# A change to a kernel

A Trainium2 kernel in raw Bass. Each change is traced through the code before it is run; then its result is given, and at the end why.

## The inputs

From the reference program:

~~~python
kernel_name = 'mk_xattn_ffn_d1_seqx_r8_a7a450'
~~~

The reference program's inputs, by name, type and shape:

~~~text
x: float32 [16, 128, 256]
ctx_1024: float32 [16, 128, 128]
L0_xattn_Wq: float32 [256, 2048]
L0_xattn_Wk: float32 [128, 2048]
L0_xattn_Wv: float32 [128, 2048]
L0_xattn_Wo: float32 [2048, 256]
L0_xattn_gq: float32 [128]
L0_xattn_gk: float32 [128]
L0_ffn_w_gate: float32 [1024, 256]
L0_ffn_w_up: float32 [1024, 256]
L0_ffn_w_down: float32 [256, 1024]
L0_ffn_ln_weight: float32 [1024]
~~~

## The kernel

This version passes the check below. Parts that the changes do not touch are left out, as marked.

~~~python
from contextlib import ExitStack
import concourse.bass as bass
from concourse import mybir
from concourse.alu_op_type import AluOpType as ALU
F32 = mybir.dt.float32
F16 = mybir.dt.float16
ACT = mybir.ActivationFunctionType
AX_X = mybir.AxisListType.X
ABSMAX = bass.bass_isa.ReduceOp.absmax
RADD = bass.bass_isa.ReduceOp.add
P = 128
B, SQ, DM = 16, 128, 256
SKV, CD = 128, 128
H, D = 16, 128
INNER = H * D
FF = 1024
KT = DM // P
G, HG = 4, 4
GW = HG * D
NT = B * G
FJ = FF // P
ATT_EPS = 1e-5
LN_EPS = 1e-5
Q_EPS = 1e-5
RMS_EPS = 1e-6
TINY = 1e-15
ROUND = 12582912.0
TOP = 4096.0
H_SCALE = 256.0
Q_SHIFT = 2.0 ** -13
SQ_SHIFT = 2.0 ** -21
K_SCALE = 256.0
P_SCALE = 32768.0
O_SHIFT = 2.0 ** -12
AT_SSQ, AT_TK, AT_S, AT_TP, AT_O, AT_E = 1, 2, 3, 4, 5, 6
AT_T, AT_GU, AT_HT, AT_DN = 1, 2, 5, 6
FFN_AT = NT + AT_O - AT_GU
PREP_AT = NT - G
W_CHUNKS = 12
SLOTS = 4
def build_program(nc, x, ctx, ctxT, wq, wk, wvT, wo, gq, gk, wgT, wuT, wdT, lnw, out):
    stack = ExitStack()
    with stack:
        def sb(name, shape, dt=F32):
            return stack.enter_context(nc.sbuf_tensor(name, shape, dt))
        def pb(name, shape, dt=F32):
            return stack.enter_context(nc.psum_tensor(name, shape, dt))
        def sem(name):
            return stack.enter_context(nc.semaphore(name))
        xs = sb("xs", [P, B, DM])
        hT = sb("hT", [P, 2, KT, B * SQ], F16)
        wqs = sb("wqs", [P, 2, KT, INNER], F16)
        wks = sb("wks", [P, 2, INNER], F16)
        cTs = sb("cTs", [P, 2, B * SKV], F16)
        cs = sb("cs", [P, 2, B, CD], F16)
        As = sb("As", [P, 2, H, DM], F16)
# ... lines 57 to 61 left out
        c_f = raw[:, B * SKV:4096].rearrange("p (b n) -> p b n", b=B)
        A_raw = sb("A_raw", [P, H * DM])
        A_f = A_raw[:, :].rearrange("p (h n) -> p h n", h=H)
        wvo = sb("wvo", [P, 6144])
        wvT_f = wvo[:, 0:H * CD].rearrange("p (h c) -> p h c", h=H)
        wo_f = wvo[:, H * CD:6144].rearrange("p (h n) -> p h n", h=H)
        ident = sb("ident", [P, P], F16)
        ones = sb("ones", [P, 2], F16)
        gqk = sb("gqk", [P, 2])
        st6 = sb("st6", [P, B, 6])
        mv = sb("mv", [P, B, 2])
        rstd = sb("rstd", [P, B])
        negh = sb("negh", [P, 16])
        amax = sb("amax", [P, 4])
        wmax = sb("wmax", [P, W_CHUNKS])
        gmax = sb("gmax", [P, 4])
        scl = sb("scl", [P, 4])
        amaxA = sb("amaxA", [P, 1])
        gmaxA = sb("gmaxA", [P, 1])
        sclA = sb("sclA", [P, 1])
        gg = sb("gg", [P, 1])
        gcol = sb("gcol", [P, 1])
        epsq = sb("epsq", [P, 1])
        epsk = sb("epsk", [P, 1])
        mulq = sb("mulq", [P, 1])
        osc = sb("osc", [P, 1])
        tmp = sb("tmp", [P, 8])
        kjunk = sb("kjunk", [P, 2, GW], F16)
        kss = sb("kss", [P, 2, HG])
        kse = sb("kse", [P, 2, HG])
        rk = sb("rk", [P, 2, HG])
        kn = wvo[:, 1 * 2 * GW:2 * 2 * GW].rearrange("p (s n) -> p s n", s=2)
# ... lines 94 to 96 left out
        qsq = wvo[:, 2 * 2 * GW:3 * 2 * GW].rearrange("p (s n) -> p s n", s=2)
        qshl = sb("qshl", [P, 2, 2, GW], F16)
        qse = sb("qse", [P, 2, HG])
        rq = sb("rq", [P, 4, HG])
        smax = sb("smax", [P, 2, HG])
        nbias = sb("nbias", [P, 2, HG])
        pe = wvo[:, 3 * 2 * GW:4 * 2 * GW].rearrange("p (s n) -> p s n", s=2)
        psm = sb("psm", [P, 2, HG])
        rinv = sb("rinv", [P, 2, HG])
        pn = wvo[:, 4 * 2 * GW:5 * 2 * GW].rearrange("p (s n) -> p s n", s=2)
        phl = sb("phl", [P, 2, 2, GW], F16)
        pT = sb("pT", [P, 2, 2, GW], F16)
        hf = phl[:, 0, :, :].rearrange("p a n -> p (a n)").bitcast(F32).rearrange("p (s n) -> p s n", s=2)
        hs = phl[:, 1, :, :].rearrange("p s (a n) -> p s a n", a=2)
        ohl = sb("ohl", [P, 2, 2, GW], F16)
        KQ = pb("KQ", [P, 2 * GW])
        SO = pb("SO", [P, 2 * GW])
        KB, QB = KQ[:, 0:GW], KQ[:, GW:2 * GW]
        SB, OB = SO[:, 0:GW], SO[:, GW:2 * GW]
        TK = pb("TK", [P, 2 * GW], F16)
        TP = pb("TP", [P, 2 * GW], F16)
        EB = pb("EB", [P, 512])
        MB = pb("MB", [P, 512])
        A_banks = (SB, OB, EB[:, :], MB[:, :], KB, QB)
        x_in = [sem(f"x_in{i}") for i in range(4)]
        wq_in = sem("wq_in")
        wk_in = sem("wk_in")
        cT_in = sem("cT_in")
        c_in = sem("c_in")
        wvo_in = sem("wvo_in")
# ... lines 127 to 134 left out
        gmax_ok = sem("gmax_ok")
        scales_ok = sem("scales_ok")
        h_ok = sem("h_ok")
        hhi_ok = sem("hhi_ok")
        hlo_ok = sem("hlo_ok")
        hT_ps = sem("hT_ps")
        hT_ok = sem("hT_ok")
        w_hi = sem("w_hi")
        w_lo = sem("w_lo")
        A_ps = sem("A_ps")
        A_cp = sem("A_cp")
        Amax_ok = sem("Amax_ok")
        AgM_ok = sem("AgM_ok")
        Ascl_ok = sem("Ascl_ok")
        A_hi = sem("A_hi")
        A_lo = sem("A_lo")
        k_ps = sem("k_ps")
        ksq_ok = sem("ksq_ok")
# ... lines 153 to 202 left out
        def slots(ap, n):
            return ap.rearrange("p (s n) -> p s n", s=n)
# ... lines 205 to 247 left out
        block = stack.enter_context(nc.Block())
        def straight(step, lo, hi):
            for s in range(lo, hi):
                step(s // G, s % G)
        def steps(eng, step, ffn):
            straight(step, 0, 2 * G)
            with eng.Fori(2, B - 1) as b:
                for g in range(G):
                    step(b, g)
            straight(step, NT - G, FFN_AT)
            for s in range(G):
                step((FFN_AT + s) // G, (FFN_AT + s) % G)
                ffn(0, s)
            straight(ffn, G, 2 * G)
            with eng.Fori(2, B // G) as b:
                for g in range(G):
                    ffn(b, g)
            straight(ffn, B, B + AT_DN)
        def live(b, g, off, n=NT):
            return not isinstance(b, int) or 0 <= G * b + g - off < n
        def now(b, g):
            return G * b + g if isinstance(b, int) else -1
        def batch(b, g, off):
            return b + (g - off) // G
        def need(eng, s, b, g, off, back=0):
            k = g - off + 1 - back
            if isinstance(b, int):
                if G * b + k > 0:
                    eng.wait_ge(s, G * b + k)
            else:
                eng.wait_ge(s, b * G + k)
        def pairs(matmul, out, left, right, start, stop):
            for n, (i, j) in enumerate(((0, 0), (0, 1), (1, 0))):
                last = matmul(out, lhsT=left(i), rhs=right(j), start=start and n == 0, stop=stop and n == 2)
            return last
        def heads(ap):
            return ap.rearrange("p (h n) -> p h n", h=HG)
        def spread(ap, n):
            return ap.rearrange("p (h a) -> p h a", a=1).to_broadcast([P, HG, n])
        def part(n, c):
            return lambda i: (wks[:, i, c] if n == "k" else wqs[:, i, :, c])
        def group_cols(g):
            return slice(g * GW, (g + 1) * GW)
        splits = [(lambda i: cTs[:, i, 0:512], cT_f[:, 0:512], 1)]
        for g in range(G):
            splits.append((part("k", group_cols(g)), wk_f[:, group_cols(g)], 2))
            splits.append((part("q", group_cols(g)), wq_f[:, :, group_cols(g)], 0))
        splits.append((lambda i: cTs[:, i, 512:B * SKV], cT_f[:, 512:B * SKV], 1))
        splits.append((lambda i: cs[:, i, :, :], c_f[:, :, :], 1))
        SPLIT_AT = {-1: (0, 3), 0: (3, 5), 1: (5, 7), 2: (7, 9), 3: (9, 10), 4: (10, 11)}
        W_SPLIT, CT_SPLIT, C_SPLIT = 9, 10, 11
        ln_parts = (slice(0, B - 1), slice(B - 1, B))
        @block.sync
        def _(sp):
            for i in range(4):
                sp.dma_start(xs[:, 4 * i:4 * i + 4, :],
                             x[4 * i:4 * i + 4].rearrange("b p n -> p b n")).then_inc(x_in[i], 16)
            sp.dma_start(wk_f, wk).then_inc(wk_in, 16)
            sp.dma_start(wvT_f, wvT.rearrange("(h d) c -> d h c", d=D)).then_inc(wvo_in, 16)
            sp.dma_start(wo_f, wo.rearrange("(h d) n -> d h n", d=D)).then_inc(wvo_in, 16)
            sp.dma_start(c_f, ctx.rearrange("b p n -> p b n")).then_inc(c_in, 16)
            sp.wait_ge(w_lo, W_SPLIT)
            for c, n, w in ((0, KT, wgT), (2048, KT, wuT), (4096, FJ, wdT)):
                sp.dma_start(stage[:, c:c + 2048].rearrange("p (k n) -> p k n", k=n),
                             w.rearrange("(k p) n -> p k n", p=P)).then_inc(ffn_in, 16)
            sp.wait_ge(w_lo, C_SPLIT)
            sp.dma_start(lnr, lnw.to_broadcast([P, FF])).then_inc(lnr_in, 16)
            for t in range(B):
                sp.wait_ge(f_out, t + 1)
                sp.dma_start(out[t], fo[:, t % 2, :]).then_inc(stored[t % 2], 16)
            for i in range(2):
                sp.wait_ge(stored[i], 16 * B // 2)
        @block.gpsimd
        def _(pool):
            pool.memset(ident[:, :], 0.0).then_inc(pchain, 1)
            pool.memset(negh[:, :], -0.5).then_inc(consts, 1)
            pool.memset(ones[:, :], 1.0).then_inc(consts, 1)
            pool.memset(roundc[:, :], ROUND).then_inc(consts, 1)
            pool.wait_ge(pchain, 1)
            pool.affine_select(out=ident[:, :], in_=ident[:, :], compare_op=ALU.not_equal, fill=1.0,
                               base=0, pattern=[[-1, P]], channel_multiplier=1).then_inc(consts, 1)
            pool.wait_ge(consts, 4)
            pool.wait_ge(stats, 1)
            pool.tensor_tensor(rstd[:, :], rstd[:, :], negh[:, 0:B], ALU.pow).then_inc(rstd_ok, 1)
            for b in range(B):
                pool.wait_ge(hhi_ok, b + 1)
                pool.tensor_tensor(hs[:, b % 2, 1, :], hf[:, b % 2, :], hs[:, b % 2, 0, :],
                                   ALU.subtract).then_inc(hlo_ok, 1)
            pool.wait_ge(amax_ok, 1)
            pool.partition_all_reduce(gmax[:, :], amax[:, :], P, ABSMAX).then_inc(gmax_ok, 1)
            def step(b, g):
                if live(b, g, 2):
                    s = (g - 2) % 2
                    need(pool, qse_ok, b, g, 2)
                    need(pool, exp_ok, b, g, 2, 4)
                    pool.tensor_tensor(rq[:, (g - 2) % 4, :], qse[:, s, :], negh[:, 0:HG],
                                       ALU.pow).then_inc(rq_ok, 1)
                if live(b, g, 2):
                    s = (g - 2) % 2
                    need(pool, khi_ok, b, g, 2)
                    pool.tensor_tensor(khl[:, s, 1, :], kn[:, s, :], khl[:, s, 0, :],
                                       ALU.subtract).then_inc(klo_ok, 1)
                if now(b, g) == 2:
                    pool.wait_ge(Amax_ok, 1)
                    pool.partition_all_reduce(gmaxA[:, :], amaxA[:, :], P, ABSMAX).then_inc(AgM_ok, 1)
                if live(b, g, 4):
                    s = (g - 4) % 2
                    need(pool, phi_ok, b, g, 4)
                    need(pool, pT_ps, b, g, 4, 2)
                    pool.tensor_tensor(phl[:, s, 1, :], pn[:, s, :], phl[:, s, 0, :],
                                       ALU.subtract).then_inc(plo_ok, 1)
                if live(b, g, 0):
                    s = g % 2
                    need(pool, kse_ok, b, g, 0)
                    need(pool, kn_ok, b, g, 0, 2)
                    pool.tensor_tensor(rk[:, s, :], kse[:, s, :], negh[:, 0:HG],
                                       ALU.pow).then_inc(rk_ok, 1)
                if live(b, g, 0):
                    s = g % 2
                    need(pool, qsq_ok, b, g, 0)
                    need(pool, ssq_ps, b, g, 0, 2)
                    pool.tensor_tensor(qshl[:, s, 1, :], qsq[:, s, :], qshl[:, s, 0, :],
                                       ALU.subtract).then_inc(qslo_ok, 1)
                if now(b, g) == PREP_AT:
                    pool.wait_ge(wsum_ok, 3)
                    pool.partition_all_reduce(gsum[:, :], absum[:, :], P, RADD).then_inc(wgs_ok, 1)
            def ffn(b, g):
                for i, c in enumerate(ln_parts):
# ... lines 376 to 381 left out
                if live(b, g, 3, B):
# ... lines 383 to 388 left out
                    pool.tensor_tensor(hrr[:, r, :], hva[:, r, :], negh[:, 0:1],
                                       ALU.pow).then_inc(f_rr, 1)
            steps(pool, step, ffn)
        @block.scalar
        def _(act):
            act.dma_start(cT_f, ctxT).then_inc(cT_in, 16)
            act.dma_start(gqk[:, 0:1], gq).then_inc(g_in, 16)
            act.dma_start(gqk[:, 1:2], gk).then_inc(g_in, 16)
            act.dma_start(wq_f, wq.rearrange("(k p) n -> p k n", p=P)).then_inc(wq_in, 16)
            def copy_scaled(o, i, s):
                return act.activation(o, i, ACT.Copy, scale=s)
            def h_high(b):
                act.wait_ge(h_ok, b + 1)
                if b >= 2:
                    act.wait_ge(hT_ps, b - 1)
                act.copy(hs[:, b % 2, 0, :], hf[:, b % 2, :]).then_inc(hhi_ok, 1)
            def h_out(b):
                act.wait_ge(hT_ps, b + 1)
                bank = (TK, TP)[b % 2]
                act.copy(hT[:, :, :, b * SQ:(b + 1) * SQ],
                         bank[:, 0:512].rearrange("p (a k n) -> p a k n", a=2, k=KT)).then_inc(hT_ok, 1)
            for b in range(B):
                h_high(b)
                if b >= 1:
                    h_out(b - 1)
            h_out(B - 1)
            def wvo_out(lo, hi):
                for i in range(lo, hi):
                    act.wait_ge(A_ps, i + 1)
                    act.copy(A_f[:, 2 * i:2 * i + 2, :],
                             A_banks[i % 6].rearrange("p (h n) -> p h n", h=2)).then_inc(A_cp, 1)
            wvo_out(0, 2)
            act.wait_ge(scales_ok, 1)
            def split(at):
                for dst, src, n in splits[slice(*SPLIT_AT.get(at, (0, 0)))]:
                    if at == 4:
                        act.wait_ge(c_in, 16)
                    copy_scaled(dst(0), src, scl[:, n:n + 1]).then_inc(w_hi, 1)
            split(-1)
            wvo_out(2, 8)
            def step(b, g):
                split(now(b, g) if now(b, g) in range(5) else None)
                if now(b, g) == 4:
                    act.wait_ge(Ascl_ok, 1)
                    copy_scaled(As[:, 0, :, :], A_f, sclA[:, 0:1]).then_inc(A_hi, 1)
                if live(b, g, 0):
                    s = g % 2
                    need(act, q_ps, b, g, 0)
                    need(act, s_ps, b, g, 0, 4)
                    copy_scaled(qhl[:, g, 0, :], QB, gcol[:, 0:1])
                    need(act, qslo_ok, b, g, 0, 2)
                    act.activation(qsq[:, s, :], QB, ACT.Square, scale=SQ_SHIFT)
                    need(act, ssq_ps, b, g, 0, 2)
                    act.activation(qshl[:, s, 0, :], QB, ACT.Square, scale=SQ_SHIFT).then_inc(qsq_ok, 1)
                if live(b, g, 0):
                    s = g % 2
                    need(act, k_ps, b, g, 0)
                    need(act, kse_ok, b, g, 0, 2)
                    for h in range(HG):
                        c = slice(h * D, (h + 1) * D)
                        ins = act.activation(kjunk[:, s, c], KB[:, c], ACT.Square, accum_out=kss[:, s, h:h + 1])
                    ins.then_inc(ksq_ok, 1)
                if live(b, g, AT_O):
                    s = (g - AT_O) % 2
                    need(act, o_ps, b, g, AT_O)
                    need(act, e_ps, b, g, AT_O, 2)
                    act.activation(ohl[:, s, 0, :], OB, ACT.Copy, scale=O_SHIFT).then_inc(ohi_ok, 1)
                if live(b, g, 1):
                    s = (g - 1) % 2
                    need(act, kn_ok, b, g, 1)
                    need(act, kT_ps, b, g, 1, 2)
                    act.copy(khl[:, s, 0, :], kn[:, s, :]).then_inc(khi_ok, 1)
                if live(b, g, AT_S):
                    s = (g - AT_S) % 2
                    need(act, nb_ok, b, g, AT_S)
                    need(act, pn_ok, b, g, AT_S, 2)
                    for h in range(HG):
                        c = slice(h * SKV, (h + 1) * SKV)
                        ins = act.activation(pe[:, s, c], SB[:, c], ACT.Exp,
                                             scale=rq[:, (g - AT_S) % 4, h:h + 1],
                                             bias=nbias[:, s, h:h + 1], accum_out=psm[:, s, h:h + 1])
                    ins.then_inc(exp_ok, 1)
                if PREP_AT < now(b, g) <= PREP_AT + 6:
                    i = G * b + g - PREP_AT - 1
                    c = slice(i * 1024, (i + 1) * 1024)
                    act.wait_ge(wscl_ok, 1)
                    act.activation(stage[:, c], stage[:, c], ACT.Identity, scale=winv[:, i // 2:i // 2 + 1],
                                   bias=roundc[:, 0:1]).then_inc(wr_ok, 1)
            def ffn(b, g):
# ... lines 478 to 494 left out
                if live(b, g, AT_HT, B):
                    s = (g - AT_HT) % 2
                    need(act, f_hT_ps, b, g, AT_HT)
                    need(act, f_y, b, g, AT_HT, 2)
                    act.copy(hqT[:, s, :, :], TP[:, :].rearrange("p (j n) -> p j n", j=FJ)).then_inc(f_hT, 1)
                if live(b, g, 0, B):
                    s, r = g % 2, g % SLOTS
# ... lines 502 to 507 left out
        def _(dve):
            count = [0]
            def link(ins):
                count[0] += 1
                ins.then_inc(chain, 1)
                dve.wait_ge(chain, count[0])
# ... lines 514 to 518 left out
            for b in range(B):
                ins = dve.bn_aggr(mv[:, b, :], st6[:, b, :])
            link(ins)
            dve.tensor_scalar(rstd[:, :], mv[:, :, 1], LN_EPS, None, ALU.add).then_inc(stats, 1)
            dve.wait_ge(g_in, 32)
            link(dve.tensor_tensor(gg[:, :], gqk[:, 0:1], gqk[:, 1:2], ALU.mult))
            dve.tensor_reduce(amax[:, 3:4], gg[:, :], axis=AX_X, op=ALU.max, apply_absolute_value=True)
            dve.wait_ge(cT_in, 16)
            dve.tensor_reduce(amax[:, 1:2], cT_f, axis=AX_X, op=ALU.max, apply_absolute_value=True)
            dve.wait_ge(rstd_ok, 1)
            link(dve.tensor_scalar(rstd[:, :], rstd[:, :], H_SCALE, None, ALU.mult))
            for b in range(B):
                if b >= 2:
                    dve.wait_ge(hlo_ok, b - 1)
                dve.tensor_scalar(hf[:, b % 2, :], xs[:, b, :], mv[:, b, 0:1], rstd[:, b:b + 1],
                                  ALU.subtract, ALU.mult).then_inc(h_ok, 1)
                i = b - (B - W_CHUNKS)
                if i >= 0:
                    n = (8 + i) % W_CHUNKS
                    dve.wait_ge(*((wk_in, 16) if n >= 8 else (wq_in, 16)))
                    ins = dve.tensor_reduce(wmax[:, n:n + 1], stage[:, n * 512:(n + 1) * 512], axis=AX_X,
                                            op=ALU.max, apply_absolute_value=True)
            link(ins)
            dve.tensor_reduce(amax[:, 0:1], wmax[:, 0:8], axis=AX_X, op=ALU.max)
            dve.tensor_reduce(amax[:, 2:3], wmax[:, 8:12], axis=AX_X, op=ALU.max).then_inc(amax_ok, 1)
            dve.wait_ge(gmax_ok, 1)
            link(dve.tensor_scalar(tmp[:, 0:4], gmax[:, :], TINY, None, ALU.max))
            link(dve.reciprocal(tmp[:, 4:8], tmp[:, 0:4]))
            link(dve.tensor_scalar(scl[:, :], tmp[:, 4:8], TOP, None, ALU.mult))
            link(dve.tensor_scalar(epsk[:, :], scl[:, 1:2], scl[:, 2:3], None, ALU.mult))
            dve.tensor_scalar(epsq[:, :], scl[:, 0:1], scl[:, 0:1], Q_EPS * 2.0 ** -19, ALU.mult, ALU.mult)
            dve.tensor_scalar(mulq[:, :], tmp[:, 7:8], tmp[:, 7:8], 2.0 ** 32, ALU.mult, ALU.mult)
            link(dve.tensor_scalar(epsk[:, :], epsk[:, :], epsk[:, :], D * Q_EPS, ALU.mult, ALU.mult))
            dve.tensor_scalar(gcol[:, :], gg[:, :], tmp[:, 7:8], Q_SHIFT, ALU.mult, ALU.mult).then_inc(scales_ok, 1)
            def split(at):
                lo, hi = SPLIT_AT.get(at, (0, 0))
                for i in range(lo, hi):
                    dst, src, n = splits[i]
                    dve.wait_ge(w_hi, i + 1)
                    dve.scalar_tensor_tensor(out=dst(1), in0=src, scalar=scl[:, n:n + 1], in1=dst(0),
                                             op0=ALU.mult, op1=ALU.subtract).then_inc(w_lo, 1)
            split(-1)
            def setup(s):
                split(s)
                if s == 2:
                    dve.wait_ge(A_cp, H // 2)
                    dve.tensor_reduce(amaxA[:, :], A_raw[:, :], axis=AX_X, op=ALU.max,
                                      apply_absolute_value=True).then_inc(Amax_ok, 1)
                if s == 3:
                    dve.wait_ge(AgM_ok, 1)
                    link(dve.tensor_scalar(gmaxA[:, :], gmaxA[:, :], TINY, None, ALU.max))
                    link(dve.reciprocal(sclA[:, :], gmaxA[:, :]))
                    link(dve.tensor_scalar(sclA[:, :], sclA[:, :], TOP, None, ALU.mult))
                    link(dve.tensor_scalar(osc[:, :], scl[:, 1:2], sclA[:, :], P_SCALE * O_SHIFT,
                                           ALU.mult, ALU.mult))
                    dve.reciprocal(osc[:, :], osc[:, :]).then_inc(Ascl_ok, 1)
                if s == 5:
                    dve.wait_ge(A_hi, 1)
                    dve.scalar_tensor_tensor(out=As[:, 1, :, :], in0=A_f, scalar=sclA[:, 0:1],
                                             in1=As[:, 0, :, :], op0=ALU.mult, op1=ALU.subtract).then_inc(A_lo, 1)
            def step(b, g):
                if now(b, g) in range(6):
                    setup(now(b, g))
                if live(b, g, 4):
                    s = (g - 4) % 2
                    need(dve, exp_ok, b, g, 4)
                    dve.reciprocal(rinv[:, s, :], psm[:, s, :]).then_inc(rinv_ok, 1)
                if live(b, g, 5):
                    s = (g - 5) % 2
# ... lines 588 to 597 left out
                if live(b, g, 4):
                    s = (g - 4) % 2
                    need(dve, pn_ok, b, g, 4)
                    need(dve, pT_ps, b, g, 4, 2)
                    dve.tensor_copy(phl[:, s, 0, :], pn[:, s, :]).then_inc(phi_ok, 1)
                if live(b, g, 0):
                    s = g % 2
                    need(dve, qsq_ok, b, g, 0)
                    dve.scalar_tensor_tensor(out=qhl[:, g, 1, :], in0=QB, scalar=gcol[:, 0:1],
                                             in1=qhl[:, g, 0, :], op0=ALU.mult,
                                             op1=ALU.subtract).then_inc(qlo_ok, 1)
                if live(b, g, AT_S):
                    s, r = (g - AT_S) % 2, (g - AT_S) % 4
                    need(dve, s_ps, b, g, AT_S)
                    dve.tensor_reduce(smax[:, s, :], heads(SB), axis=AX_X, op=ALU.max).then_inc(smax_ok, 1)
                if live(b, g, 0):
                    s = g % 2
# ... lines 615 to 625 left out
                if live(b, g, AT_O):
                    s = (g - AT_O) % 2
                    need(dve, ohi_ok, b, g, AT_O)
                    dve.scalar_tensor_tensor(out=ohl[:, s, 1, :], in0=OB, scalar=O_SHIFT,
                                             in1=ohl[:, s, 0, :], op0=ALU.mult,
                                             op1=ALU.subtract).then_inc(olo_ok, 1)
                if live(b, g, AT_TK):
                    s = (g - AT_TK) % 2
# ... lines 634 to 648 left out
                if (g - AT_E) % G == G - 1 and live(b, g, AT_E):
                    bb = batch(b, g, AT_E)
                    need(dve, e_ps, b, g, AT_E)
                    dve.scalar_tensor_tensor(out=xs[:, bb, :], in0=EB[:, 0:DM], scalar=osc[:, 0:1],
                                             in1=xs[:, bb, :], op0=ALU.mult, op1=ALU.add).then_inc(x1_ok, 1)
                if (g - AT_E - 1) % G == G - 1 and live(b, g, AT_E + 1):
                    bb = batch(b, g, AT_E + 1)
                    dve.wait_ge(x1_ok, bb + 1)
                    dve.bn_stats(st6[:, bb, :], xs[:, bb, :]).then_inc(f_st, 1)
                if now(b, g) in (5, 6, 7):
                    n = now(b, g) - 5
                    dve.wait_ge(ffn_in, 48)
                    dve.tensor_reduce(absum[:, n:n + 1], stage[:, n * 2048:(n + 1) * 2048], axis=AX_X,
                                      op=ALU.add, apply_absolute_value=True).then_inc(wsum_ok, 1)
                if now(b, g) == PREP_AT:
                    dve.wait_ge(wgs_ok, 1)
                    link(dve.tensor_scalar(wmean[:, :], gsum[:, :], 1.0 / (DM * FF), 1e-5, ALU.mult, ALU.max))
                    dve.reciprocal(winv[:, :], wmean[:, :]).then_inc(wscl_ok, 1)
                if PREP_AT + 2 <= now(b, g) < PREP_AT + 8:
# ... lines 668 to 670 left out
                    link(dve.tensor_scalar(stage[:, c], stage[:, c], -ROUND, -1.0, ALU.add, ALU.max))
                    dve.tensor_scalar(tern[:, c], stage[:, c], 1.0, None, ALU.min).then_inc(wc_ok, 1)
            def ffn(b, g):
                for i, c in enumerate(ln_parts):
                    if now(b, g) == i * G:
# ... lines 676 to 678 left out
                        link(ins)
                        dve.tensor_scalar(fvar[:, c], mv[:, c, 1], LN_EPS, None, ALU.add).then_inc(f_va, 1)
                    if now(b, g) == i * (2 * G - 1):
                        dve.wait_ge(f_rs, i + 1)
                if now(b, g) == 0:
                    dve.wait_ge(q_ps, NT)
                if live(b, g, 4, B):
                    s, r = (g - 4) % 2, (g - 4) % SLOTS
                    need(dve, f_hw, b, g, 4)
                    dve.tensor_reduce(ham[:, r, :], hw[:, s, :], axis=AX_X, op=ALU.max,
                                      apply_absolute_value=True).then_inc(f_hm, 1)
                if live(b, g, 1, B):
                    s = (g - 1) % 2
                    need(dve, f_xr, b, g, 1)
                    need(dve, f_xT_ps, b, g, 1, 2)
                    dve.tensor_scalar(fxq[:, s, :], fxr[:, s, :], -ROUND, None, ALU.add).then_inc(f_xq, 1)
                if live(b, g, 4, B):
                    r = (g - 4) % SLOTS
                    need(dve, f_hm, b, g, 4)
                    need(dve, f_rr, b, g, 4)
                    dve.tensor_scalar(hcl[:, r, :], ham[:, r, :], hrr[:, r, :], 1e-5,
                                      ALU.mult, ALU.max).then_inc(f_hc, 1)
                if live(b, g, 0, B):
                    s, t = g % 2, b * G + g
                    need(dve, f_xr, b, g, 0, 2)
                    dve.tensor_scalar(fx[:, s, :], xs[:, t, :], mv[:, t, 0:1], fvar[:, bass.ds(t, 1)],
                                      ALU.subtract, ALU.mult).then_inc(f_fx, 1)
                if live(b, g, 4, B):
                    r = (g - 4) % SLOTS
                    need(dve, f_hc, b, g, 4)
                    dve.reciprocal(hin[:, r, :], hcl[:, r, :]).then_inc(f_hi, 1)
                if live(b, g, 0, B):
                    s, r = g % 2, g % SLOTS
                    need(dve, f_fx, b, g, 0)
                    dve.tensor_reduce(xam[:, r, :], fx[:, s, :], axis=AX_X, op=ALU.max,
                                      apply_absolute_value=True).then_inc(f_xm, 1)
                if live(b, g, 4, B):
                    r = (g - 4) % SLOTS
# ... lines 717 to 721 left out
                if live(b, g, 0, B):
                    r = g % SLOTS
                    need(dve, f_xm, b, g, 0)
                    dve.tensor_scalar(xcl[:, r, :], xam[:, r, :], 1e-5, None, ALU.max).then_inc(f_xc, 1)
                if live(b, g, 3, B):
                    r = (g - 3) % SLOTS
# ... lines 728 to 735 left out
                if live(b, g, AT_DN, B):
# ... lines 737 to 740 left out
                    dve.scalar_tensor_tensor(out=fo[:, s, :], in0=EB[:, 0:DM], scalar=hcd[:, r, :],
                                             in1=xs[:, t, :], op0=ALU.mult, op1=ALU.add).then_inc(f_out, 1)
                if live(b, g, 0, B):
                    r = g % SLOTS
                    need(dve, f_xi, b, g, 0)
                    need(dve, f_hh, b, g, 0, 4)
                    dve.tensor_scalar(xcg[:, r, :], wmean[:, 0:2], xcl[:, r, :], 1.0 / 127, ALU.mult, ALU.mult)
                    dve.tensor_scalar(xsc[:, r, :], xin[:, r, :], 127.0, None, ALU.mult).then_inc(f_sx, 1)
                if live(b, g, AT_GU, B):
                    s, r = (g - AT_GU) % 2, (g - AT_GU) % SLOTS
# ... lines 751 to 761 left out
                if live(b, g, 4, B):
                    s = (g - 4) % 2
                    need(dve, f_hr, b, g, 4)
                    need(dve, f_hT_ps, b, g, 4, 2)
                    dve.tensor_scalar(hq[:, s, :], hr[:, s, :], -ROUND, None, ALU.add).then_inc(f_hq, 1)
            steps(dve, step, ffn)
        @block.tensor
        def _(te):
            te.wait_ge(consts, 4)
            for b in range(B):
                te.wait_ge(hlo_ok, b + 1)
                if b >= 2:
                    te.wait_ge(hT_ok, b - 1)
                bank = (TK, TP)[b % 2]
                for a in range(2):
                    for k in range(KT):
                        c = (a * KT + k) * P
                        ins = te.transpose(bank[:, c:c + P], hs[:, b % 2, a, k * P:(k + 1) * P], ident[:, :])
                ins.then_inc(hT_ps, 1)
            te.wait_ge(wvo_in, 32)
            for i in range(H // 2):
                if i >= 6:
                    te.wait_ge(A_cp, i - 5)
                for j in range(2):
                    ins = te.matmul(A_banks[i % 6][:, j * DM:(j + 1) * DM], lhsT=wvT_f[:, 2 * i + j, :],
                                    rhs=wo_f[:, 2 * i + j, :], start=True, stop=True)
                ins.then_inc(A_ps, 1)
            te.wait_ge(hT_ok, B)
            te.wait_ge(A_cp, H // 2)
            def step(b, g):
                if live(b, g, 0):
                    if now(b, g) in range(G):
                        te.wait_ge(w_lo, 3 + 2 * g)
                    if now(b, g) == G:
                        te.wait_ge(w_lo, CT_SPLIT)
                    tok = bass.ds(b * SKV, SKV)
                    need(te, qlo_ok, b, g, 0, 1)
                    for h in range(HG):
                        c = slice((g * HG + h) * D, (g * HG + h + 1) * D)
                        for k in range(KT):
                            ins = pairs(te.matmul, QB[:, h * SQ:(h + 1) * SQ], lambda i: wqs[:, i, k, c],
                                        lambda j: hT[:, j, k, tok], k == 0, k == KT - 1)
                    ins.then_inc(q_ps, 1)
                if live(b, g, 0):
                    tok = bass.ds(b * SKV, SKV)
                    need(te, kn_ok, b, g, 0, 1)
                    pairs(te.matmul, KB, lambda i: cTs[:, i, tok],
                          lambda j: wks[:, j, g * GW:(g + 1) * GW], True, True).then_inc(k_ps, 1)
                if live(b, g, AT_E):
                    gi, s = (g - AT_E) % G, (g - AT_E) % 2
                    if now(b, g) == AT_E:
                        te.wait_ge(A_lo, 1)
                    elif gi == 0:
                        te.wait_ge(x1_ok, batch(b, g, AT_E))
                    need(te, olo_ok, b, g, AT_E)
                    for h in range(HG):
                        ins = pairs(te.matmul, EB[:, 0:DM],
                                    lambda i: ohl[:, s, i, h * SQ:(h + 1) * SQ],
                                    lambda j: As[:, j, gi * HG + h, :],
                                    gi == 0 and h == 0, gi == G - 1 and h == HG - 1)
                    ins.then_inc(e_ps, 1)
                if live(b, g, AT_O):
                    s, bb = (g - AT_O) % 2, batch(b, g, AT_O)
                    if now(b, g) == AT_O:
                        te.wait_ge(w_lo, C_SPLIT)
                    need(te, pT_ok, b, g, AT_O)
                    need(te, olo_ok, b, g, AT_O, 1)
                    pairs(te.matmul, OB, lambda i: cs[:, i, bb, :], lambda j: pT[:, s, j, :],
                          True, True).then_inc(o_ps, 1)
                if live(b, g, AT_TK):
                    s = (g - AT_TK) % 2
                    need(te, klo_ok, b, g, AT_TK)
                    need(te, kT_ok, b, g, AT_TK, 1)
                    for a in range(2):
                        for h in range(HG):
                            c = a * GW + h * P
                            ins = te.transpose(TK[:, c:c + P], khl[:, s, a, h * P:(h + 1) * P], ident[:, :])
                    ins.then_inc(kT_ps, 1)
                if live(b, g, AT_S):
# ... lines 841 to 912 left out
_OUT = (B, SQ, DM)
def kernel(x, ctx_1024, L0_xattn_Wq, L0_xattn_Wk, L0_xattn_Wv, L0_xattn_Wo, L0_xattn_gq, L0_xattn_gk,
# ... lines 915 to 936 left out
    args = [nc.dram_tensor(k, v.shape, mybir.dt.from_np(v.dtype), kind="ExternalInput").ap()
            for k, v in arrays.items()]
    args.append(nc.dram_tensor("out_0", _OUT, F32, kind="ExternalOutput").ap())
# ... lines 940 to 943 left out
~~~

## The check

Each version is built for the chip and then run in the instruction-level simulator with its race detector on. The run must end, and the outputs must be finite and agree with the reference within bounds. A version can fail by a data race, a semaphore race, a deadlock, NaN or inf, wrong values, a read of memory that it has not written, or a refusal by the build. The simulator fills memory that was never written with NaN and refuses most reads of bytes that still belong to an earlier tile. The race detector takes semaphore waits and drains, with what follows from them, as order. Queue order serves between TensorE's matmuls and transposes, except in the row-tile case below; on another engine it does not order a compute instruction's write after an earlier compute instruction's read, whatever the distance. It also counts as data races, when nothing orders them, two engines on one PSUM bank and 32-partition quadrant, reads included; two matmuls from different row tiles of one tiling mode into one bank and quadrant; and two Pool instructions in which different Q7 cores both read or both write the same 16 partitions, the cores being counted from each operand's start partition. A wait on an engine's compute instruction covers its earlier compute instructions. Most reads of SBUF or PSUM bytes last written under another tensor's name are refused, padding included.

## Change 1, to the kernel above

~~~diff
--- before.py
+++ after.py
@@ -36,6 +36,8 @@
 AT_T, AT_GU, AT_HT, AT_DN = 1, 2, 5, 6
 FFN_AT = NT + AT_O - AT_GU
 PREP_AT = NT - G
+LN_SLOTS = 4
+WVO_AT = 12
 W_CHUNKS = 12
 SLOTS = 4
 def build_program(nc, x, ctx, ctxT, wq, wk, wvT, wo, gq, gk, wgT, wuT, wdT, lnw, out):
@@ -76,7 +78,8 @@
         wmax = sb("wmax", [P, W_CHUNKS])
         gmax = sb("gmax", [P, 4])
         scl = sb("scl", [P, 4])
-        amaxA = sb("amaxA", [P, 1])
+        amaxA = sb("amaxA", [P, 4])
+        gmaxA4 = sb("gmaxA4", [P, 4])
         gmaxA = sb("gmaxA", [P, 1])
         sclA = sb("sclA", [P, 1])
         gg = sb("gg", [P, 1])
@@ -106,8 +109,9 @@
         pn = wvo[:, 4 * 2 * GW:5 * 2 * GW].rearrange("p (s n) -> p s n", s=2)
         phl = sb("phl", [P, 2, 2, GW], F16)
         pT = sb("pT", [P, 2, 2, GW], F16)
-        hf = phl[:, 0, :, :].rearrange("p a n -> p (a n)").bitcast(F32).rearrange("p (s n) -> p s n", s=2)
-        hs = phl[:, 1, :, :].rearrange("p s (a n) -> p s a n", a=2)
+        hf = A_raw[:, 0:LN_SLOTS * DM].rearrange("p (s n) -> p s n", s=LN_SLOTS)
+        hs = A_raw[:, LN_SLOTS * DM:2 * LN_SLOTS * DM].bitcast(F16).rearrange(
+            "p (s a n) -> p s a n", s=LN_SLOTS, a=2)
         ohl = sb("ohl", [P, 2, 2, GW], F16)
         KQ = pb("KQ", [P, 2 * GW])
         SO = pb("SO", [P, 2 * GW])
@@ -141,8 +145,10 @@
         hT_ok = sem("hT_ok")
         w_hi = sem("w_hi")
         w_lo = sem("w_lo")
+        c_hi = sem("c_hi")
+        c_lo = sem("c_lo")
         A_ps = sem("A_ps")
-        A_cp = sem("A_cp")
+        A_cp = [sem(f"A_cp{i}") for i in range(2)]
         Amax_ok = sem("Amax_ok")
         AgM_ok = sem("AgM_ok")
         Ascl_ok = sem("Ascl_ok")
@@ -293,9 +299,8 @@
             splits.append((part("k", group_cols(g)), wk_f[:, group_cols(g)], 2))
             splits.append((part("q", group_cols(g)), wq_f[:, :, group_cols(g)], 0))
         splits.append((lambda i: cTs[:, i, 512:B * SKV], cT_f[:, 512:B * SKV], 1))
-        splits.append((lambda i: cs[:, i, :, :], c_f[:, :, :], 1))
-        SPLIT_AT = {-1: (0, 3), 0: (3, 5), 1: (5, 7), 2: (7, 9), 3: (9, 10), 4: (10, 11)}
-        W_SPLIT, CT_SPLIT, C_SPLIT = 9, 10, 11
+        SPLIT_AT = {-1: (0, 3), 0: (3, 5), 1: (5, 7), 2: (7, 9), 3: (9, 10)}
+        W_SPLIT, CT_SPLIT = 9, 10
         ln_parts = (slice(0, B - 1), slice(B - 1, B))
         @block.sync
         def _(sp):
@@ -310,7 +315,8 @@
             for c, n, w in ((0, KT, wgT), (2048, KT, wuT), (4096, FJ, wdT)):
                 sp.dma_start(stage[:, c:c + 2048].rearrange("p (k n) -> p k n", k=n),
                              w.rearrange("(k p) n -> p k n", p=P)).then_inc(ffn_in, 16)
-            sp.wait_ge(w_lo, C_SPLIT)
+            sp.wait_ge(w_lo, CT_SPLIT)
+            sp.wait_ge(c_lo, 1)
             sp.dma_start(lnr, lnw.to_broadcast([P, FF])).then_inc(lnr_in, 16)
             for t in range(B):
                 sp.wait_ge(f_out, t + 1)
@@ -331,10 +337,14 @@
             pool.tensor_tensor(rstd[:, :], rstd[:, :], negh[:, 0:B], ALU.pow).then_inc(rstd_ok, 1)
             for b in range(B):
                 pool.wait_ge(hhi_ok, b + 1)
-                pool.tensor_tensor(hs[:, b % 2, 1, :], hf[:, b % 2, :], hs[:, b % 2, 0, :],
-                                   ALU.subtract).then_inc(hlo_ok, 1)
+                s = b % LN_SLOTS
+                pool.tensor_tensor(hs[:, s, 1, :], hf[:, s, :], hs[:, s, 0, :], ALU.subtract).then_inc(hlo_ok, 1)
             pool.wait_ge(amax_ok, 1)
             pool.partition_all_reduce(gmax[:, :], amax[:, :], P, ABSMAX).then_inc(gmax_ok, 1)
+            pool.wait_ge(scales_ok, 1)
+            pool.wait_ge(c_in, 16)
+            pool.tensor_scalar(cs[:, 0, :, :], c_f, scl[:, 1:2], None, ALU.mult)
+            pool.tensor_scalar(c_f, c_f, scl[:, 1:2], None, ALU.mult).then_inc(c_hi, 1)
             def step(b, g):
                 if live(b, g, 2):
                     s = (g - 2) % 2
@@ -347,9 +357,12 @@
                     need(pool, khi_ok, b, g, 2)
                     pool.tensor_tensor(khl[:, s, 1, :], kn[:, s, :], khl[:, s, 0, :],
                                        ALU.subtract).then_inc(klo_ok, 1)
+                if now(b, g) == 0:
+                    pool.wait_ge(c_hi, 1)
+                    pool.tensor_tensor(cs[:, 1, :, :], c_f, cs[:, 0, :, :], ALU.subtract).then_inc(c_lo, 1)
                 if now(b, g) == 2:
-                    pool.wait_ge(Amax_ok, 1)
-                    pool.partition_all_reduce(gmaxA[:, :], amaxA[:, :], P, ABSMAX).then_inc(AgM_ok, 1)
+                    pool.wait_ge(Amax_ok, 2)
+                    pool.partition_all_reduce(gmaxA4[:, :], amaxA[:, :], P, ABSMAX).then_inc(AgM_ok, 1)
                 if live(b, g, 4):
                     s = (g - 4) % 2
                     need(pool, phi_ok, b, g, 4)
@@ -399,9 +412,9 @@
                 return act.activation(o, i, ACT.Copy, scale=s)
             def h_high(b):
                 act.wait_ge(h_ok, b + 1)
-                if b >= 2:
-                    act.wait_ge(hT_ps, b - 1)
-                act.copy(hs[:, b % 2, 0, :], hf[:, b % 2, :]).then_inc(hhi_ok, 1)
+                if b >= LN_SLOTS:
+                    act.wait_ge(hT_ps, b - LN_SLOTS + 1)
+                act.copy(hs[:, b % LN_SLOTS, 0, :], hf[:, b % LN_SLOTS, :]).then_inc(hhi_ok, 1)
             def h_out(b):
                 act.wait_ge(hT_ps, b + 1)
                 bank = (TK, TP)[b % 2]
@@ -409,28 +422,29 @@
                          bank[:, 0:512].rearrange("p (a k n) -> p a k n", a=2, k=KT)).then_inc(hT_ok, 1)
             for b in range(B):
                 h_high(b)
-                if b >= 1:
-                    h_out(b - 1)
+                if b >= 2:
+                    h_out(b - 2)
+            h_out(B - 2)
             h_out(B - 1)
             def wvo_out(lo, hi):
-                for i in range(lo, hi):
+                for i in range(lo, hi, 2):
                     act.wait_ge(A_ps, i + 1)
                     act.copy(A_f[:, 2 * i:2 * i + 2, :],
-                             A_banks[i % 6].rearrange("p (h n) -> p h n", h=2)).then_inc(A_cp, 1)
-            wvo_out(0, 2)
+                             A_banks[i % 6].rearrange("p (h n) -> p h n", h=2)).then_inc(A_cp[0], 1)
+            wvo_out(0, 4)
             act.wait_ge(scales_ok, 1)
             def split(at):
                 for dst, src, n in splits[slice(*SPLIT_AT.get(at, (0, 0)))]:
-                    if at == 4:
-                        act.wait_ge(c_in, 16)
                     copy_scaled(dst(0), src, scl[:, n:n + 1]).then_inc(w_hi, 1)
             split(-1)
-            wvo_out(2, 8)
+            wvo_out(4, 8)
             def step(b, g):
-                split(now(b, g) if now(b, g) in range(5) else None)
-                if now(b, g) == 4:
+                if now(b, g) in range(4):
+                    split(now(b, g))
+                if now(b, g) in range(4, 8):
                     act.wait_ge(Ascl_ok, 1)
-                    copy_scaled(As[:, 0, :, :], A_f, sclA[:, 0:1]).then_inc(A_hi, 1)
+                    hg = slice(g * HG, (g + 1) * HG)
+                    copy_scaled(As[:, 0, hg, :], A_f[:, hg, :], sclA[:, 0:1]).then_inc(A_hi, 1)
                 if live(b, g, 0):
                     s = g % 2
                     need(act, q_ps, b, g, 0)
@@ -528,9 +542,9 @@
             dve.wait_ge(rstd_ok, 1)
             link(dve.tensor_scalar(rstd[:, :], rstd[:, :], H_SCALE, None, ALU.mult))
             for b in range(B):
-                if b >= 2:
-                    dve.wait_ge(hlo_ok, b - 1)
-                dve.tensor_scalar(hf[:, b % 2, :], xs[:, b, :], mv[:, b, 0:1], rstd[:, b:b + 1],
+                if b >= LN_SLOTS:
+                    dve.wait_ge(hlo_ok, b - LN_SLOTS + 1)
+                dve.tensor_scalar(hf[:, b % LN_SLOTS, :], xs[:, b, :], mv[:, b, 0:1], rstd[:, b:b + 1],
                                   ALU.subtract, ALU.mult).then_inc(h_ok, 1)
                 i = b - (B - W_CHUNKS)
                 if i >= 0:
@@ -541,6 +555,10 @@
             link(ins)
             dve.tensor_reduce(amax[:, 0:1], wmax[:, 0:8], axis=AX_X, op=ALU.max)
             dve.tensor_reduce(amax[:, 2:3], wmax[:, 8:12], axis=AX_X, op=ALU.max).then_inc(amax_ok, 1)
+            def wvo_out(i):
+                dve.wait_ge(A_ps, i + 1)
+                dve.tensor_copy(A_f[:, 2 * i:2 * i + 2, :],
+                                A_banks[i % 6].rearrange("p (h n) -> p h n", h=2)).then_inc(A_cp[1], 1)
             dve.wait_ge(gmax_ok, 1)
             link(dve.tensor_scalar(tmp[:, 0:4], gmax[:, :], TINY, None, ALU.max))
             link(dve.reciprocal(tmp[:, 4:8], tmp[:, 0:4]))
@@ -550,6 +568,9 @@
             dve.tensor_scalar(mulq[:, :], tmp[:, 7:8], tmp[:, 7:8], 2.0 ** 32, ALU.mult, ALU.mult)
             link(dve.tensor_scalar(epsk[:, :], epsk[:, :], epsk[:, :], D * Q_EPS, ALU.mult, ALU.mult))
             dve.tensor_scalar(gcol[:, :], gg[:, :], tmp[:, 7:8], Q_SHIFT, ALU.mult, ALU.mult).then_inc(scales_ok, 1)
+            dve.wait_ge(hT_ps, B)
+            for i in range(1, 5, 2):
+                wvo_out(i)
             def split(at):
                 lo, hi = SPLIT_AT.get(at, (0, 0))
                 for i in range(lo, hi):
@@ -558,27 +579,32 @@
                     dve.scalar_tensor_tensor(out=dst(1), in0=src, scalar=scl[:, n:n + 1], in1=dst(0),
                                              op0=ALU.mult, op1=ALU.subtract).then_inc(w_lo, 1)
             split(-1)
-            def setup(s):
-                split(s)
-                if s == 2:
-                    dve.wait_ge(A_cp, H // 2)
-                    dve.tensor_reduce(amaxA[:, :], A_raw[:, :], axis=AX_X, op=ALU.max,
-                                      apply_absolute_value=True).then_inc(Amax_ok, 1)
-                if s == 3:
+            for i in range(5, 8, 2):
+                wvo_out(i)
+            def step(b, g):
+                if now(b, g) in range(4):
+                    split(now(b, g))
+                if now(b, g) in (1, 2):
+                    dve.wait_ge(A_cp[0], H // 4)
+                    dve.wait_ge(A_cp[1], H // 4)
+                    for n in (2 * g - 2, 2 * g - 1):
+                        ins = dve.tensor_reduce(amaxA[:, n:n + 1], A_raw[:, n * 1024:(n + 1) * 1024], axis=AX_X,
+                                                op=ALU.max, apply_absolute_value=True)
+                    ins.then_inc(Amax_ok, 1)
+                if now(b, g) == 3:
                     dve.wait_ge(AgM_ok, 1)
+                    link(dve.tensor_reduce(gmaxA[:, :], gmaxA4[:, :], axis=AX_X, op=ALU.max))
                     link(dve.tensor_scalar(gmaxA[:, :], gmaxA[:, :], TINY, None, ALU.max))
                     link(dve.reciprocal(sclA[:, :], gmaxA[:, :]))
                     link(dve.tensor_scalar(sclA[:, :], sclA[:, :], TOP, None, ALU.mult))
                     link(dve.tensor_scalar(osc[:, :], scl[:, 1:2], sclA[:, :], P_SCALE * O_SHIFT,
                                            ALU.mult, ALU.mult))
                     dve.reciprocal(osc[:, :], osc[:, :]).then_inc(Ascl_ok, 1)
-                if s == 5:
-                    dve.wait_ge(A_hi, 1)
-                    dve.scalar_tensor_tensor(out=As[:, 1, :, :], in0=A_f, scalar=sclA[:, 0:1],
-                                             in1=As[:, 0, :, :], op0=ALU.mult, op1=ALU.subtract).then_inc(A_lo, 1)
-            def step(b, g):
-                if now(b, g) in range(6):
-                    setup(now(b, g))
+                if now(b, g) in range(4, 8):
+                    dve.wait_ge(A_hi, g + 1)
+                    hg = slice(g * HG, (g + 1) * HG)
+                    dve.scalar_tensor_tensor(out=As[:, 1, hg, :], in0=A_f[:, hg, :], scalar=sclA[:, 0:1],
+                                             in1=As[:, 0, hg, :], op0=ALU.mult, op1=ALU.subtract).then_inc(A_lo, 1)
                 if live(b, g, 4):
                     s = (g - 4) % 2
                     need(dve, exp_ok, b, g, 4)
@@ -767,6 +793,13 @@
             steps(dve, step, ffn)
         @block.tensor
         def _(te):
+            def wvo_product(i):
+                if i >= 6:
+                    te.wait_ge(A_cp[i % 2], (i - 6) // 2 + 1)
+                for j in range(2):
+                    ins = te.matmul(A_banks[i % 6][:, j * DM:(j + 1) * DM], lhsT=wvT_f[:, 2 * i + j, :],
+                                    rhs=wo_f[:, 2 * i + j, :], start=True, stop=True)
+                ins.then_inc(A_ps, 1)
             te.wait_ge(consts, 4)
             for b in range(B):
                 te.wait_ge(hlo_ok, b + 1)
@@ -776,18 +809,17 @@
                 for a in range(2):
                     for k in range(KT):
                         c = (a * KT + k) * P
-                        ins = te.transpose(bank[:, c:c + P], hs[:, b % 2, a, k * P:(k + 1) * P], ident[:, :])
+                        ins = te.transpose(bank[:, c:c + P], hs[:, b % LN_SLOTS, a, k * P:(k + 1) * P], ident[:, :])
                 ins.then_inc(hT_ps, 1)
-            te.wait_ge(wvo_in, 32)
-            for i in range(H // 2):
-                if i >= 6:
-                    te.wait_ge(A_cp, i - 5)
-                for j in range(2):
-                    ins = te.matmul(A_banks[i % 6][:, j * DM:(j + 1) * DM], lhsT=wvT_f[:, 2 * i + j, :],
-                                    rhs=wo_f[:, 2 * i + j, :], start=True, stop=True)
-                ins.then_inc(A_ps, 1)
+                if b == WVO_AT:
+                    te.wait_ge(wvo_in, 32)
+                if WVO_AT <= b < WVO_AT + 6:
+                    wvo_product(b - WVO_AT)
+            for i in range(B - WVO_AT, H // 2):
+                wvo_product(i)
             te.wait_ge(hT_ok, B)
-            te.wait_ge(A_cp, H // 2)
+            for s in A_cp:
+                te.wait_ge(s, H // 4)
             def step(b, g):
                 if live(b, g, 0):
                     if now(b, g) in range(G):
@@ -809,9 +841,11 @@
                           lambda j: wks[:, j, g * GW:(g + 1) * GW], True, True).then_inc(k_ps, 1)
                 if live(b, g, AT_E):
                     gi, s = (g - AT_E) % G, (g - AT_E) % 2
-                    if now(b, g) == AT_E:
-                        te.wait_ge(A_lo, 1)
-                    elif gi == 0:
+                    if now(b, g) in (AT_E, AT_E + 1):
+                        te.wait_ge(A_lo, now(b, g) - AT_E + 1)
+                    if now(b, g) == 2 * G:
+                        te.wait_ge(A_lo, G)
+                    if now(b, g) != AT_E and gi == 0:
                         te.wait_ge(x1_ok, batch(b, g, AT_E))
                     need(te, olo_ok, b, g, AT_E)
                     for h in range(HG):
@@ -823,7 +857,7 @@
                 if live(b, g, AT_O):
                     s, bb = (g - AT_O) % 2, batch(b, g, AT_O)
                     if now(b, g) == AT_O:
-                        te.wait_ge(w_lo, C_SPLIT)
+                        te.wait_ge(c_lo, 1)
                     need(te, pT_ok, b, g, AT_O)
                     need(te, olo_ok, b, g, AT_O, 1)
                     pairs(te.matmul, OB, lambda i: cs[:, i, bb, :], lambda j: pT[:, s, j, :],
~~~

### Trace

1. The diff in order.
- Constants `LN_SLOTS = 4`, `WVO_AT = 12`.
- `amaxA` becomes [P, 4]; `gmaxA4` is new.
- `hf` and `hs` move from `phl` to `A_raw`: fp32 columns 0:1024 and 1024:2048, four slots each.
- New semaphores `c_hi`, `c_lo`; `A_cp` becomes two.
- The `cs` split leaves `splits`; `C_SPLIT` goes.
- sync: the `lnr` load waits on `CT_SPLIT` and `c_lo`.
- Pool: four-slot low part; two `tensor_scalar` on `c_f`; a subtract in step 0; `Amax_ok` 2.
- Scalar: four-slot `h_high`, `h_out` two behind, even `wvo_out`, `As` high in four parts.
- Vector: four-slot `hf`, odd `wvo_out`, `amaxA` in four chunks, `As` low in four parts.
- Tensor: products 0..3 between transposes 12..15, new `A_cp`, `A_lo` and `c_lo` waits.

2. Do four slots hold for `hf`? Vector at b=4 waits `hlo_ok` 1, which is Pool's subtract of b=0, itself behind `hhi_ok` 1, so both readers of slot 0 are done. At b=15 it waits 12, which is b=11, the same slot 3. Closed by `dve.wait_ge(hlo_ok, b - LN_SLOTS + 1)`.

3. Does `hs` hold? Scalar at b=4 waits `hT_ps` 1, the transposes of b=0, which had waited for Pool's low part. Pool's write of the low slot at b=4 waits `hhi_ok` 5, which carries that wait. At b=15 the counts are 12 and 16. Closed.

4. Can the later `h_out` lock up? Transpose b waits `hT_ok` b-1. Scalar at b runs `h_high(b)` (needs transpose b-4) and then `h_out(b-2)` (needs transpose b-2, which needs `hT_ok` b-3, given by `h_out(b-4)`). At b=15 `h_out(13)` runs, then 14 and 15. There is no cycle, and 16 increments are made.

5. Does product output in `A_raw` overwrite live slots? Product i goes to columns 512i:512i+512. Copies 0 and 1 land on `hf`, 2 and 3 on `hs`. Scalar starts after `h_out(15)`, behind `hT_ps` 16; Vector after `dve.wait_ge(hT_ps, B)`. Transpose 15 waited `hlo_ok` 16, so every reader is finished. The name stays `A_raw`; the view is 2048 halves = 4*2*256.

6. PSUM banks: `TK` and `TP` serve transposes; products 0..5 use SB, OB, EB, MB, KB, QB. Product 6 reuses SB and waits `A_cp[0]` 1, Scalar's copy 0. Product 7 reuses OB and waits `A_cp[1]` 1, Vector's copy 1. Copies on the two engines are always in different banks. Vector's copy 7 waits `A_ps` 8, given after product 7, whose wait was met by copy 1. No collision and no cycle. Each `A_cp` ends at 4 = `H // 4`.

7. `wvo` is rewritten by `kn`, `qsq`, `pe`, `pn`. `qsq` follows `q_ps`, after all products on the TensorE queue; Vector passes `A_ps` 8 before its steps. The printed lines close this. The writer of `kn` is in lines left out.

8. The new Pool block:
`pool.tensor_scalar(cs[:, 0, :, :], c_f, scl[:, 1:2], None, ALU.mult)`
`pool.tensor_scalar(c_f, c_f, scl[:, 1:2], None, ALU.mult).then_inc(c_hi, 1)`
Inputs first: `scales_ok` 1 comes from Vector's `gcol` instruction, after `scl`; `c_in` 16 covers the load. Operands are SBUF, the scalar is [P, 1], so Pool may execute it.

9. What orders the second against the first? The first reads all of `c_f` (2048 floats on 128 partitions), the second writes those same bytes. The first has no `then_inc`, and no `wait_ge` or drain stands between them. The check states that queue order on an engine other than TensorE does not order a write after an earlier read, whatever the distance. The Trainium skill's GPSIMD page says that completion gates only what waits on the instruction's semaphore and does not hold back the next Pool instruction. The later `pool.wait_ge(c_hi, 1)` comes after both. Each Q7 core serves its own 16 partitions, so values might come out right, but the unordered pair is still there. The write of `c_f` races with the read of `c_f`, on every schedule.

10. Is the third instruction ordered? Its `c_hi` wait covers the two before it, so its reads of `c_f` and `cs` are ordered. The `lnr` load waits `c_lo` 1, and TensorE waits it at step 5. Fine.

11. The `A` maximum: at steps 1 and 2 Vector waits both `A_cp` at 4, reduces chunks 0,1 and then 2,3; `Amax_ok` reaches 2. Pool at step 2 waits 2, writes `gmaxA4`. Vector at step 3 waits `AgM_ok`, and links the rest. Vector reaches step 2's increment with no need for Pool's step 2 in the printed lines. Closed.

12. `As` in parts: Scalar at 4..7 gives `A_hi` 1..4, Vector waits g+1 and gives `A_lo` 1..4. TensorE waits 1 at step 6 and 2 at step 7. The line `if now(b, g) == 2 * G` looks for 8, but `straight(step, 0, 2 * G)` ends at 7 and in the `Fori` `now` gives -1, so this wait is never emitted. Does e at step 8 (heads 8..11) then race? At step (2, 0) TensorE first runs `need(te, qlo_ok, b, g, 0, 1)`, a wait for 8. The eighth `qlo_ok` is Vector's step 7, after its fourth `As` part. A wait on a compute instruction covers its engine's earlier compute instructions, so it closes.

13. Ranking. Step 9 is certain and occurs before the main steps: a Pool write after a Pool read of `c_f` with no semaphore. Nothing else found fails; the dead wait of step 12 is harmless. The forecast is a data race on `c_f`.

Verdict before the run: it fails with a data race (chance of passing: 8 in 100).

### Result

The version passed the check.

## Why change 1 passed

A near version was refused by the build:

~~~text
ValueError: I-152: Engine Pool is invalid for TensorScalarPtr instruction. Must be DVE. A scalar_tensor_tensor runs only on the Vector engine (DVE), and the compiler refuses the program. Use nc.vector.scalar_tensor_tensor
  line 973, in kernel: build_program(nc, *args)
  line 326, in build_program: @block.gpsimd
  line 348, in _: pool.scalar_tensor_tensor(out=cs[:, 1, :, :], in0=c_f, scalar=scl[:, 1:2], in1=cs[:, 0, :, :],
~~~

From that version to this one:

~~~diff
--- before.py
+++ after.py
@@ -38,5 +38,5 @@
 PREP_AT = NT - G
 LN_SLOTS = 4
-WVO_AT = 10
+WVO_AT = 12
 W_CHUNKS = 12
 SLOTS = 4
@@ -344,8 +344,6 @@
             pool.wait_ge(scales_ok, 1)
             pool.wait_ge(c_in, 16)
-            pool.tensor_scalar(cs[:, 0, :, :], c_f, scl[:, 1:2], None, ALU.mult).then_inc(c_hi, 1)
-            pool.wait_ge(c_hi, 1)
-            pool.scalar_tensor_tensor(out=cs[:, 1, :, :], in0=c_f, scalar=scl[:, 1:2], in1=cs[:, 0, :, :],
-                                      op0=ALU.mult, op1=ALU.subtract).then_inc(c_lo, 1)
+            pool.tensor_scalar(cs[:, 0, :, :], c_f, scl[:, 1:2], None, ALU.mult)
+            pool.tensor_scalar(c_f, c_f, scl[:, 1:2], None, ALU.mult).then_inc(c_hi, 1)
             def step(b, g):
                 if live(b, g, 2):
@@ -360,4 +358,7 @@
                     pool.tensor_tensor(khl[:, s, 1, :], kn[:, s, :], khl[:, s, 0, :],
                                        ALU.subtract).then_inc(klo_ok, 1)
+                if now(b, g) == 0:
+                    pool.wait_ge(c_hi, 1)
+                    pool.tensor_tensor(cs[:, 1, :, :], c_f, cs[:, 0, :, :], ALU.subtract).then_inc(c_lo, 1)
                 if now(b, g) == 2:
                     pool.wait_ge(Amax_ok, 2)
@@ -439,5 +440,5 @@
             wvo_out(4, 8)
             def step(b, g):
-                if now(b, g) in SPLIT_AT:
+                if now(b, g) in range(4):
                     split(now(b, g))
                 if now(b, g) in range(4, 8):
@@ -582,5 +583,5 @@
                 wvo_out(i)
             def step(b, g):
-                if now(b, g) in SPLIT_AT:
+                if now(b, g) in range(4):
                     split(now(b, g))
                 if now(b, g) in (1, 2):
~~~

The riskiest place is the new Pool block. `pool.tensor_scalar(cs[:, 0, :, :], c_f, ...)` reads `c_f`, and the next instruction overwrites `c_f`. Both use the same view on 128 partitions from the same start, so each Q7 core rewrites only partitions it read itself. The GPSIMD page of the Trainium skill says core k starts instruction N+1 once it finishes its share of N, which supports this order on the chip.

The check's wording, that queue order outside TensorE does not order a write after an earlier read, points the other way, yet no race was reported. Why the detector reported none is not shown.

The real read-after-write is closed by `pool.wait_ge(c_hi, 1)`. It covers the `cs` high part too, although that instruction carries no increment. `c_lo` then guards the `lnr` load and TensorE.

The near version computed the low part with `pool.scalar_tensor_tensor(out=cs[:, 1, :, :], ...)`. Its message gives the deciding rule for that form: it runs only on the Vector engine. The passing lines scale `c_f` in place and use `pool.tensor_tensor(cs[:, 1, :, :], c_f, cs[:, 0, :, :], ALU.subtract)`, so no Pool instruction has that form. The price is the overwrite of `c_f`.

The trace in hindsight. The forecast was wrong. Step 9 concluded that "the write of `c_f` races with the read of `c_f`, on every schedule". It applied the check's general queue sentence to Pool and treated it as certain. The same step noted that each Q7 core serves its own 16 partitions, but set this aside.

The printed lines show two full-width instructions with identical `c_f` operands, so no core writes partitions that another core reads. The GPSIMD page's warning concerns a different core's partitions. The check's sentence taken literally does support the forecast; why no race was reported is not shown.

Step 8 declared the Pool operands legal from memory space and scalar shape alone. It did not ask whether the instruction form is allowed on Pool, which is exactly what the near version failed. The conclusion held for `tensor_scalar`. The counts in steps 2 to 6, 11 and 12 recount correctly, and the unreachable `now(b, g) == 2 * G` wait is covered by `qlo_ok` at 8.

To carry over. When a split moves to Pool, check that each instruction form is allowed there. On the chip, by the GPSIMD page, an in-place rewrite of the same full-width view is a weaker race suspicion than one that crosses cores; the check's sentence makes no such difference.
